# A change to a kernel

A Trainium2 kernel in raw Bass. Each change is traced through the code before it is run; then its result is given, and at the end why.

## The inputs

The reference program's inputs, by name, type and shape:

~~~text
x: float32 [16, 256, 512]
ctx_1024: float32 [16, 256, 512]
g_xattn: float32 [1]
g_ffn: float32 [1]
L0_xattn_igate_w: float32 [8, 1536]
L0_xattn_igate_b: float32 [8]
L0_xattn_fgate_w: float32 [8, 1536]
L0_xattn_fgate_b: float32 [8]
L0_xattn_ln_scale: float32 [512]
L0_ffn_router_w: float32 [16, 512]
L0_ffn_expert_gate: float32 [16, 512, 256]
L0_ffn_expert_up: float32 [16, 512, 256]
L0_ffn_expert_down: float32 [16, 256, 512]
L0_ffn_shared_gate: float32 [512, 512]
L0_ffn_shared_up: float32 [512, 512]
L0_ffn_shared_down: float32 [512, 512]
~~~

## The kernel

This version passes the check below. Parts that the changes do not touch are left out, as marked.

~~~python
from contextlib import ExitStack
import concourse.bass as bass
from concourse import mybir
F32 = mybir.dt.float32
F32R = mybir.dt.float32r
BF16 = mybir.dt.bfloat16
I32 = mybir.dt.int32
U32 = mybir.dt.uint32
ALU = mybir.AluOpType
ACT = mybir.ActivationFunctionType
AX_X = mybir.AxisListType.X
P = 128
B, S, D = 16, 256, 512
# ... lines 14 to 19 left out
T = B * S
# ... lines 21 to 38 left out
    def __init__(self, sem, per=1, start=0):
        self.sem, self.per, self.start = sem, per, start
    def upto(self, n, k=None):
        value = n * self.per + (self.per if k is None else k)
        if isinstance(value, int) and value <= 0:
            return 0
        return value + self.start
class Item:
    def __init__(self, i, offset):
        self.i, self.offset = i, offset
        self.n = i * 2 + offset
        self.half = i + offset // 2
        self.par = offset % 2
    def __add__(self, k):
        return Item(self.i, self.offset + k)
def flamingo_kernel(nc, x, ctx_in, g_xattn, g_ffn, igate_w, igate_b, fgate_w, fgate_b, ln_scale,
# ... lines 55 to 61 left out
    with ExitStack() as stack:
# ... lines 63 to 159 left out
        all_hot = sb("all_hot", [P, B, ST * TOPK, E], BF16)
        all_slot = sb("all_slot", [P, B, ST * TOPK])
        all_w = sb("all_w", [P, B, ST * TOPK])
# ... lines 163 to 174 left out
        y_slot_f = sb("y_slot_f", [P, B * ST * TOPK])
        y_slot = sb("y_slot", [P, B * ST * TOPK], U32)
# ... lines 177 to 198 left out
        x_in = [event(f"x_in{k}", 16) for k in range(2)]
        c_in = [event(f"c_in{k}", 16) for k in range(2)]
        v_made = event("v_made")
# ... lines 202 to 210 left out
        ctxT_made = event("ctxT_made", ST)
# ... lines 212 to 274 left out
        xt_lo_made = event("xt_lo_made")
        aT_hi_made = event("aT_hi_made")
        gu_made = event("gu_made")
        act_tanh_made = event("act_tanh_made")
        act_silu_made = event("act_silu_made")
        act_made = event("act_made")
        act_turned = event("act_turned")
        actT_made = event("actT_made")
        y_made = event("y_made", start=1)
        y_copied = event("y_copied")
        y_stored = [event(f"y_stored{k}", 16) for k in range(2)]
        y_at_made = event("y_at_made")
        y_got = [event(f"y_got{k}", 16 * TOPK) for k in range(4)]
        fin_step = event("fin_step")
        fin_made = event("fin_made")
        out_stored = [event(f"out_stored{k}", 16) for k in range(4)]
        N_SMALL = 8
        N_SHARED = 3
        def apart(eng):
            eng.sem_inc(stood.sem, 1)
        block = stack.enter_context(nc.Block())
        @block.sync
        def _(sp):
            def load_x(b):
                sp.dma_start(base_out[:, bass.ds(b.n * ST, ST), :],
                             x_tok[bass.ds(b.n, 1)].rearrange("a p j d -> (a p) j d")).then_inc(x_in[b.par].sem, 16)
            def load_ctx(b):
                sp.dma_start(cs_in[:, b.par, :, :], c_tok[bass.ds(b.n, 1)].rearrange("a p j d -> (a p) j d")
                             ).then_inc(c_in[b.par].sem, 16)
# ... lines 304 to 321 stand in the diff
            sp.wait_ge(pads_made.sem, pads_made.upto(0))
            with sp.Fori(0, E) as e:
                row = sp.value_load(pad_tab[0:1, bass.ds(e, 1)], min_val=0, max_val=DUMP - P)
                sp.dma_start(routed_x[bass.ds(row, P), :], zeros[:, :]).then_inc(padded.sem, 16)
            sp.dma_start(routed_x[DUMP:DUMP + P, :], zeros[:, :]).then_inc(padded.sem, 16)
            sp.wait_ge(tables_made.sem, tables_made.upto(0))
            for par in range(2):
                sp.wait_ge(scattered[par].sem, scattered[par].upto(B // 2 - 1))
            sp.wait_ge(padded.sem, padded.upto(E))
            for n in range(XRING - 1):
                load_tile(n, n)
            def store_tile(t, par):
                sp.wait_ge(y_copied.sem, y_copied.upto(t))
                apart(sp)
                sp.dma_start(routed_y[bass.ds(t * P, P), :], y_out[:, par, :]).then_inc(y_stored[par].sem, 16)
            def turn(n, k, ahead=True):
                if ahead:
                    sp.wait_ge(xt_turned.sem, xt_turned.upto(n - 1))
                    apart(sp)
                    load_tile(n + XRING - 1, (k + XRING - 1) % XRING)
                store_tile(n, k % 2)
            turn(0, 0)
            turn(1, 1)
            turn(2, 2)
            turn(3, 3)
            with sp.Fori(0, (TILES - 2 * XRING) // XRING) as i:
                for k in range(XRING):
                    turn(i * XRING + XRING + k, k)
            for n in range(TILES - XRING, TILES):
                turn(n, n % XRING, n + XRING - 1 < TILES)
            with sp.Fori(0, NT // 4) as i:
                for k in range(4):
                    n = i * 4 + k
                    sp.wait_ge(fin_made.sem, fin_made.upto(n))
                    sp.dma_start(out_tok[bass.ds(n * P, P), :], fin[k]).then_inc(out_stored[k].sem, 16)
            for k in range(4):
                sp.wait_ge(out_stored[k].sem, out_stored[k].upto(NT // 4 - 1))
        @block.gpsimd
        def _(pool):
# ... lines 361 to 404 left out
                    pool.dma_start(to, src).then_inc(expert_dma[k].sem, 16)
            def values(b):
                pool.wait_ge(c_in[b.par].sem, c_in[b.par].upto(b.half))
                pool.wait_ge(pv_made.sem, pv_made.upto(b.n - 2))
                apart(pool)
                g.tensor_copy(v_aug[:, b.par, :, :, 0:DH],
                              cs_in[:, b.par, :, :].rearrange("p j (h d) -> p j h d", h=NH)
                              ).then_inc(v_made.sem, 1)
            def scatter(b):
                pool.wait_ge(slots_made.sem, slots_made.upto(b.n))
                apart(pool)
                for j in range(ST):
                    for k in range(TOPK):
                        c = j * TOPK + k
                        pool.indirect_dma_start(
                            out=routed_x, in_=x2n[:, b.par, j, :], in_offset=None,
                            out_offset=bass.IndirectOffsetOnAxis(ap=slot_u[:, b.par, c:c + 1], axis=0),
                        ).then_inc(scattered[b.par].sem, 16)
            def rstd(b, made, var, to, told):
                pool.wait_ge(made.sem, made.upto(b.n))
                g.tensor_tensor(to[:, :], var[:, :], minus_half[:, :], ALU.pow).then_inc(told.sem, 1)
            def stats(b):
                rstd(b, ln_var_made, ln_var, ln_rstd, ln_rstd_made)
            def h_stats(b):
                rstd(b, h_var_made, h_var, h_rstd, h_rstd_made)
            def x2_stats(b):
                rstd(b, x2_var_made, x2_var, x2_rstd, x2_rstd_made)
            def keep(b, m):
                pool.wait_ge(sh_hi_made.sem, sh_hi_made.upto(b.n, m + 1))
# ... lines 434 to 471 stand in the diff
            for e in range(RING):
                load_expert(e, e)
            pool.wait_ge(sh_down_made.sem, sh_down_made.upto(B - 1))
            pool.wait_ge(expert_dma[1].sem, expert_dma[1].upto(0))
            g.tensor_tensor(w_ring[:, 1, 0, :], stage[1], one[:, :].to_broadcast([P, EW]), ALU.mult).then_inc(expert_hi_in.sem, 1)
            pool.wait_ge(expert_hi_in.sem, expert_hi_in.upto(0))
            pool.wait_ge(expert_in.sem, expert_in.upto(0))
            g.tensor_tensor(w_ring[:, 1, 1, :], stage[1], w_ring[:, 1, 0, :], ALU.subtract
                            ).then_inc(expert_in.sem, 1)
            load_expert(2, 0)
            pool.wait_ge(expert_in.sem, expert_in.upto(1))
            load_expert(3, 1)
            pool.wait_ge(tables_made.sem, tables_made.upto(0))
            def split_expert(e, k, lap):
                used = pool.value_load(first_tab[0:1, bass.ds(e - 1, 1)], min_val=0, max_val=TILES)
                pool.wait_ge(y_made.sem, used + y_made.start)
                apart(pool)
                pool.wait_ge(expert_dma[k].sem, expert_dma[k].upto(lap))
                apart(pool)
                g.tensor_tensor(w_ring[:, k, 0, :], stage[k], one[:, :].to_broadcast([P, EW]), ALU.mult).then_inc(expert_hi_in.sem, 1)
                pool.wait_ge(expert_hi_in.sem, expert_hi_in.upto(e - 1))
                apart(pool)
                g.tensor_tensor(w_ring[:, k, 1, :], stage[k], w_ring[:, k, 0, :], ALU.subtract
                                ).then_inc(expert_in.sem, 1)
            with pool.Fori(1, E // 2 - 1) as lap:
                for k in range(2):
                    split_expert(lap * 2 + k, k, lap)
                    pool.wait_ge(expert_in.sem, expert_in.upto(lap * 2 + k))
                    apart(pool)
# ... lines 501 to 505 left out
            def gather(n, k):
                pool.wait_ge(y_at_made.sem, y_at_made.upto(n))
                apart(pool)
# ... lines 509 to 515 left out
            with pool.Fori(1, NT // 4) as i:
# ... lines 517 to 520 left out
        def _(act):
# ... lines 522 to 541 left out
            def turn_ctx(b, j):
                act.wait_ge(ctx_turned.sem, ctx_turned.upto(b.n, j + 1))
                act.wait_ge(qk_made.sem, qk_made.upto(b.n - 2))
                turn_out(j, ctxT[:, b.par]).then_inc(ctxT_made.sem, 1)
# ... lines 546 to 571 left out
            def top(b):
                act.wait_ge(gap_made.sem, gap_made.upto(b.n))
                s.activation(gap_exp[:, :], gap[:, :], ACT.Exp).then_inc(gap_exp_made.sem, 1)
# ... lines 575 to 581 left out
                s.copy(sh_actT[:, 0, m, :], sh_act[:, m % 2, :]).then_inc(sh_hi_made.sem, 1)
            def split_shared():
                act.wait_ge(weights_in.sem, weights_in.upto(N_SHARED - 1))
                s.copy(sh_flat[:, 0, :], sh_in).then_inc(shared_hi_in.sem, 1)
            def step(t, front=True, attend=True, route=True, rest=True):
                F, A, G, H = t + 1, t, t + -1, t + -2
                if attend:
                    head(A, 0)
                if rest:
                    keep(H, 1)
                    shared(H, 2)
                if attend:
                    head(A, 1)
                if front:
                    turn_ctx(F, 0)
                if rest:
                    keep(H, 2)
                    shared(H, 3)
                if attend:
                    head(A, 2)
                if front:
                    turn_ctx(F, 1)
                if rest:
                    keep(H, 3)
                if attend:
                    head(A, 3)
                if front:
                    turn_x(F, 0)
                if attend:
# ... lines 611 to 616 stand in the diff
                    turn(G, 0)
                if attend:
                    head(A, 6)
                if route:
                    turn(G, 1)
                if attend:
                    head(A, 7)
                if front:
# ... lines 625 to 632 stand in the diff
            step(Item(0, -1), attend=False, route=False, rest=False)
            split_shared()
# ... lines 635 to 643 stand in the diff
            act.wait_ge(expert_dma[0].sem, expert_dma[0].upto(0))
            act.wait_ge(sh_down_made.sem, sh_down_made.upto(B - 1))
            s.copy(w_ring[:, 0, 0, :], stage[0]).then_inc(expert0_hi_in.sem, 1)
            def copy_x(t):
                act.wait_ge(xt_turned.sem, xt_turned.upto(t.n))
                s.copy(xtT[:, 0, t.par, :], bank[t.par][:, :]).then_inc(xtT_made.sem, 1)
            def tanh_gate(t):
                act.wait_ge(gu_made.sem, gu_made.upto(t.n))
                s.activation(act_t[:, t.par, :], bank[2 + t.par][:, 0:I], ACT.Tanh, scale=0.5
                             ).then_inc(act_tanh_made.sem, 1)
            def copy_y(t):
                act.wait_ge(y_made.sem, y_made.upto(t.n))
                act.wait_ge(y_stored[t.par].sem, y_stored[t.par].upto(t.half - 1))
                s.copy(y_out[:, t.par, :], bank[5 + t.par][:, :]).then_inc(y_copied.sem, 1)
            def expert_step(t, ahead2=True, ahead1=True):
                if ahead2:
                    copy_x(t + 2)
                if ahead1:
                    tanh_gate(t + 1)
                copy_y(t)
            copy_x(Item(0, 0))
            copy_x(Item(0, 1))
            tanh_gate(Item(0, 0))
            expert_step(Item(0, 0))
            expert_step(Item(0, 1))
            with act.Fori(0, (TILES - 4) // 2) as i:
                expert_step(Item(i, 2))
                expert_step(Item(i, 3))
            expert_step(Item(0, TILES - 2), ahead2=False)
            expert_step(Item(0, TILES - 1), ahead2=False, ahead1=False)
        @block.tensor
        def _(pe):
# ... lines 676 to 689 left out
            def turn(b, j, front):
# ... lines 691 to 694 left out
                else:
                    pe.wait_ge(xnT_made.sem, xnT_made.upto(B - 1))
                turn_tile(x2n[:, b.par, j, :]).then_inc(x2_turned.sem, 1)
            def turn_ctx(b, j):
                pe.wait_ge(c_in[b.par].sem, c_in[b.par].upto(b.half))
                pe.wait_ge(ctxT_made.sem, ctxT_made.upto(b.n, j))
# ... lines 701 to 704 left out
            def turn_x(b, j):
                pe.wait_ge(xn_made.sem, xn_made.upto(b.n, j + 1))
                pe.wait_ge(ctxT_made.sem, ctxT_made.upto(b.n))
                pe.wait_ge(xnT_made.sem, xnT_made.upto(b.n, j))
                turn_tile(xn[:, :]).then_inc(xn_turned.sem, 1)
            def gates_pe(b):
                pe.wait_ge(xnT_made.sem, xnT_made.upto(b.n))
                pe.wait_ge(ctxT_made.sem, ctxT_made.upto(b.n))
# ... lines 713 to 717 left out
            def columns(b, route):
# ... lines 719 to 723 left out
                apart(pe)
# ... lines 725 to 727 left out
            def head(b, h):
# ... lines 729 to 732 left out
                pe.wait_ge(ctxT_made.sem, ctxT_made.upto(b.n))
# ... lines 734 to 745 left out
            def pv(b, h):
                k = h % 2
                pe.wait_ge(c_made.sem, c_made.upto(b.n, h + 1))
                pe.wait_ge(v_made.sem, v_made.upto(b.n))
# ... lines 750 to 778 left out
            def logits_pe(b):
                pe.wait_ge(logit_row_made.sem, logit_row_made.upto(b.n))
                apart(pe)
# ... lines 782 to 807 left out
            def count_rows(b):
                pe.wait_ge(chosen_made.sem, chosen_made.upto(B - 1))
                pe.wait_ge(place_step.sem, place_step.upto(B - 1, 1))
                mm(SM[:, 0:E], ones_b[:, :], taken[:, B % 2, :], start=True, stop=True).then_inc(counts_made.sem, 1)
            def step(t, front=True, attend=True, route=True, rest=True):
                F, A, G, H = t + 1, t, t + -1, t + -2
                if attend:
                    head(A, 0)
                if rest:
                    shared(H, 2)
                if attend:
                    head(A, 1)
                    pv(A, 0)
                if front:
                    turn_ctx(F, 0)
                if rest:
                    shared(H, 3)
                if attend:
                    head(A, 2)
                    pv(A, 1)
                if front:
                    turn_ctx(F, 1)
                if rest:
                    shared_down(H, 0)
                if attend:
                    head(A, 3)
                if front:
                    turn_x(F, 0)
                if attend:
                    pv(A, 2)
                    head(A, 4)
                if front:
                    turn_x(F, 1)
                if attend:
                    pv(A, 3)
                if rest:
                    shared_down(H, 1)
                if front:
                    gates_pe(F)
                if attend:
                    head(A, 5)
                if route:
                    turn(G, 0, front)
                if attend:
                    pv(A, 4)
                    head(A, 6)
                if route:
                    turn(G, 1, front)
                if rest and route:
                    rank(H, front, attend)
                if attend:
                    pv(A, 5)
                    head(A, 7)
                if route:
                    router(G, front)
                    shared(G, 0)
                    logits_pe(G)
                if attend:
                    pv(A, 6)
                if route:
                    shared(G, 1)
                if route and not attend:
                    rank(G, front, attend)
                    count_rows(G)
                if front:
                    columns(F, route)
                if attend:
                    pv(A, 7)
            step(Item(0, -1), attend=False, route=False, rest=False)
# ... lines 877 to 885 stand in the diff
            tr(SM[0:1, 0:P], tile_info[:, 2:3], ident[:, :])
            tr(SM[0:1, P:2 * P], tile_info[:, 3:4], ident[:, :]).then_inc(tables_turned.sem, 1)
            step(Item(0, B + 1), front=False, attend=False, route=False)
            def turn_rows(n, t, k):
                pe.wait_ge(xt_in[k].sem, n)
                pe.wait_ge(xt_lo_made.sem, xt_lo_made.upto(t.n - 2))
                for c in range(DC):
                    last = tr(bank[t.par][:, c * P:(c + 1) * P], xt[:, k, c * P:(c + 1) * P], ident[:, :])
                last.then_inc(xt_turned.sem, 1)
            def expert_of(t):
                return pe.value_load(expert_tab[0:1, bass.ds(t.n, 1)], min_val=0, max_val=E - 1)
            def gate_up(t, e, slot):
                pe.wait_ge(expert_in.sem, e + 1)
                pe.wait_ge(xt_lo_made.sem, xt_lo_made.upto(t.n))
                pe.wait_ge(act_made.sem, act_made.upto(t.n - 2))
                for c in range(DC):
                    for p, (w_part, x_part) in enumerate(PARTS):
                        last = mm(bank[2 + t.par][:, :], xtT[:, x_part, t.par, c * P:(c + 1) * P],
                                  w_gu[:, bass.ds(slot, 1), w_part, c, :].rearrange("p a i -> p (a i)"),
                                  start=(c + p == 0), stop=(c == DC - 1 and p == 2))
                last.then_inc(gu_made.sem, 1)
            def turn_act(t):
                pe.wait_ge(act_made.sem, act_made.upto(t.n))
                pe.wait_ge(actT_made.sem, actT_made.upto(t.n - 1))
                for c in range(IC):
                    last = tr(bank[4][:, c * P:(c + 1) * P], act_a[:, t.par, c * P:(c + 1) * P], ident[:, :])
                last.then_inc(act_turned.sem, 1)
            def down(t):
                slot = pe.snap(expert_of(t) % RING)
# ... lines 915 to 940 left out
            with pe.Fori(0, (TILES - 4) // 4) as i:
# ... lines 942 to 946 left out
        def _(dve):
# ... lines 948 to 955 left out
            v.tensor_copy(router_wT[:, 0, :, 0:E], pe_w[:, 3 * DC:4 * DC, :]).then_inc(wT_copied.sem, 1)
            dve.wait_ge(wT_copied.sem, 4)
            v.tensor_tensor(router_wT[:, 1, :, 0:E], pe_w[:, 3 * DC:4 * DC, :], router_wT[:, 0, :, 0:E], ALU.subtract
                            ).then_inc(wT_copied.sem, 1)
            for k in range(2):
                both = gate_wT[:, DC:2 * DC, k * FG:k * FG + NH]
                v.tensor_tensor(both, pe_w[:, 2 * DC:3 * DC, k * NH:(k + 1) * NH], both, ALU.add
                                ).then_inc(wT_copied.sem, 1)
            dve.wait_ge(act_const.sem, 1)
            v.tensor_scalar(ln_row[:, :], ln_row[:, :], tanh_g[:, 0:1], None, ALU.mult
                            ).then_inc(wT_copied.sem, 1)
            dve.wait_ge(wT_copied.sem, 8)
            dve.wait_ge(pool_const.sem, POOL_CONSTS)
            def base_tile(b, j):
                return base_out[:, bass.ds(b.n * ST + j, 1), :].rearrange("p a d -> p (a d)")
            def stats(b):
                dve.wait_ge(x_in[b.par].sem, x_in[b.par].upto(b.half))
                apart(dve)
                for j in range(ST):
                    v.bn_stats(ln_stat[:, j, :], base_tile(b, j)).then_inc(ln_step.sem, 1)
                for j in range(ST):
                    dve.wait_ge(ln_step.sem, ln_step.upto(b.n, j + 1))
                    apart(dve)
                    v.bn_aggr(ln_mv[:, j, :], ln_stat[:, j, :]).then_inc(ln_step.sem, 1)
                dve.wait_ge(ln_step.sem, ln_step.upto(b.n))
                v.tensor_scalar(ln_var[:, :], ln_mv[:, :, 1], LN_EPS, None, ALU.add
                                ).then_inc(ln_var_made.sem, 1)
            def norm_front(b, j):
                dve.wait_ge(ln_rstd_made.sem, ln_rstd_made.upto(b.n))
# ... lines 985 to 991 stand in the diff
                    v.tensor_scalar(gates[rows, :], SM[rows, 0:S], gate_bias[rows, :], None, ALU.add
                                    ).then_inc(gates_read.sem, 1)
                dve.wait_ge(gates_read.sem, gates_read.upto(b.n))
                v.scalar_tensor_tensor(f_row[FG:, :], gates[FG:, :], -1.0, gates[FG:, :], ALU.mult, ALU.max
                                       ).then_inc(f_abs_made.sem, 1)
            def rows(b):
                dve.wait_ge(f_ln_made.sem, f_ln_made.upto(b.n))
                v.scalar_tensor_tensor(f_row[FG:, :], gates[FG:, :], 0.0, f_row[FG:, :],
                                       ALU.min, ALU.subtract).then_inc(row_step.sem, 1)
                dve.wait_ge(row_step.sem, row_step.upto(b.n, 1))
                v.tensor_tensor_scan(cum_row[:, :], one[FG:FG + NH, :].to_broadcast([NH, S]), f_row[FG:, :],
                                     0.0, ALU.mult, ALU.add).then_inc(row_step.sem, 1)
                dve.wait_ge(row_step.sem, row_step.upto(b.n, 2))
                v.tensor_tensor(key_max[0:NH, :], gates[0:NH, :], cum_row[:, :], ALU.subtract
                                ).then_inc(row_step.sem, 1)
                dve.wait_ge(row_step.sem, row_step.upto(b.n, 3))
                v.tensor_tensor_scan(max_row[:, :], key_max[0:NH, :], key_max[0:NH, :], -3.0e38,
                                     ALU.max, ALU.max).then_inc(row_step.sem, 1)
                dve.wait_ge(row_step.sem, row_step.upto(b.n, 4))
                v.tensor_tensor(key_max[FG:, :], max_row[:, :], cum_row[:, :], ALU.add
                                ).then_inc(row_step.sem, 1)
                dve.wait_ge(max_spread.sem, max_spread.upto(b.n - 2))
                v.tensor_copy(max_parts[0:NH, b.par, :], max_row[:, :]).then_inc(row_step.sem, 1)
                dve.wait_ge(row_step.sem, row_step.upto(b.n, 6))
                v.tensor_tensor(max_rest[:, :], max_row[:, :], max_parts[0:NH, b.par, :], ALU.subtract
                                ).then_inc(row_step.sem, 1)
                dve.wait_ge(row_step.sem, row_step.upto(b.n, 7))
                v.tensor_copy(max_mid[:, :], max_rest[:, :]).then_inc(row_step.sem, 1)
# ... lines 1020 to 1055 left out
            def h_stats(b):
                dve.wait_ge(heads_made.sem, heads_made.upto(b.n))
                apart(dve)
                for j in range(ST):
                    v.bn_stats(h_stat[:, j, :], heads[:, j, :]).then_inc(post_step.sem, 1)
                for j in range(ST):
                    dve.wait_ge(post_step.sem, post_step.upto(b.n, j + 1))
                    apart(dve)
# ... lines 1064 to 1077 left out
            def x2_stats(b):
                for j in range(ST):
                    dve.wait_ge(x2_made.sem, x2_made.upto(b.n, j + 1))
                    apart(dve)
                    v.bn_stats(x2_stat[:, j, :], base_tile(b, j)).then_inc(post_step.sem, 1)
                for j in range(ST):
                    dve.wait_ge(post_step.sem, post_step.upto(b.n, 3 * ST + j + 1))
                    apart(dve)
                    v.bn_aggr(x2_mv[:, j, :], x2_stat[:, j, :]).then_inc(post_step.sem, 1)
                dve.wait_ge(post_step.sem, post_step.upto(b.n))
                v.tensor_scalar(x2_var[:, :], x2_mv[:, :, 1], LN_EPS, None, ALU.add
                                ).then_inc(x2_var_made.sem, 1)
            def post_norm(b):
                dve.wait_ge(x2_rstd_made.sem, x2_rstd_made.upto(b.n))
                dve.wait_ge(scattered[b.par].sem, scattered[b.par].upto(b.half - 1))
# ... lines 1093 to 1102 left out
            def top(b):
                dve.wait_ge(logits_made.sem, logits_made.upto(b.n))
                apart(dve)
                for j in range(ST):
                    v.max(top8[:, j, :], logits[:, j, :]).then_inc(top_step.sem, 1)
                    dve.wait_ge(top_step.sem, top_step.upto(b.n, 2 * j + 1))
                    apart(dve)
                    v.max_index(top8_at[:, j, :], top8[:, j, :], logits[:, j, :]).then_inc(top_step.sem, 1)
                v.tensor_tensor(gap[:, :], top8[:, :, 1], top8[:, :, 0], ALU.subtract
                                ).then_inc(gap_made.sem, 1)
                dve.wait_ge(top_step.sem, top_step.upto(b.n, 2 * ST))
                v.tensor_copy(top_at[:, :, :], top8_at[:, :, 0:TOPK]).then_inc(top_step.sem, 1)
                dve.wait_ge(top_step.sem, top_step.upto(b.n, 2 * ST + 1))
                for j in range(ST):
                    for k in range(TOPK):
                        v.tensor_scalar(one_hot[:, j, k, :], expert_no[:, :], top_at[:, j, k:k + 1], None,
                                        ALU.is_equal).then_inc(hot_made.sem, 1)
                dve.wait_ge(hot_made.sem, hot_made.upto(b.n))
                v.tensor_tensor(chosen[:, :, :], one_hot[:, :, 0, :], one_hot[:, :, 1, :], ALU.add
                                ).then_inc(chosen_made.sem, 1)
                dve.wait_ge(chosen_made.sem, chosen_made.upto(b.n, 1))
                v.tensor_tensor(taken_mid[:, :], taken[:, b.par, :], chosen[:, 0, :], ALU.add
                                ).then_inc(chosen_made.sem, 1)
                dve.wait_ge(chosen_made.sem, chosen_made.upto(b.n, 2))
                dve.wait_ge(ranks_made.sem, ranks_made.upto(b.n - 1))
                v.tensor_tensor(taken[:, 1 - b.par, :], taken_mid[:, :], chosen[:, 1, :], ALU.add
                                ).then_inc(chosen_made.sem, 1)
                dve.wait_ge(gap_exp_made.sem, gap_exp_made.upto(b.n))
                v.tensor_scalar(gap_den[:, :], gap_exp[:, :], 1.0, None, ALU.add).then_inc(w_step.sem, 1)
                dve.wait_ge(w_step.sem, w_step.upto(b.n, 1))
                v.reciprocal(top_w[:, :, 0], gap_den[:, :]).then_inc(w_step.sem, 1)
                dve.wait_ge(w_step.sem, w_step.upto(b.n, 2))
                v.tensor_tensor(top_w[:, :, 1], top_w[:, :, 0], gap_exp[:, :], ALU.mult
                                ).then_inc(w_step.sem, 1)
                dve.wait_ge(w_step.sem, w_step.upto(b.n, 3))
                v.tensor_scalar(all_w[:, bass.ds(b.n, 1), :].rearrange("p a n -> p (a n)"),
                                top_w[:, :, :].rearrange("p j k -> p (j k)"), tanh_g[:, 1:2], None,
                                ALU.mult).then_inc(route_kept.sem, 1)
                v.tensor_copy(all_hot[:, bass.ds(b.n, 1)].rearrange("p a n e -> p (a n e)"),
                              one_hot[:, :, :, :].rearrange("p j k e -> p (j k e)")
                              ).then_inc(route_kept.sem, 1)
            def rank(b):
# ... lines 1145 to 1155 left out
                dve.wait_ge(scattered[b.par].sem, scattered[b.par].upto(b.half - 1))
# ... lines 1157 to 1160 left out
                dve.wait_ge(sh_tanh_made.sem, sh_tanh_made.upto(b.n, m + 1))
                dve.wait_ge(sh_lo_made.sem, sh_lo_made.upto(b.n, m - 1))
                v.scalar_tensor_tensor(sh_act[:, m % 2, :], silu_t[:, :], 1.0, GU[m][:, 0:S], ALU.add, ALU.mult
                                       ).then_inc(sh_silu_made.sem, 1)
                dve.wait_ge(sh_silu_made.sem, sh_silu_made.upto(b.n, m + 1))
                v.scalar_tensor_tensor(sh_act[:, m % 2, :], sh_act[:, m % 2, :], 0.5, GU[m][:, S:2 * S],
                                       ALU.mult, ALU.mult).then_inc(sh_act_made.sem, 1)
            def turn(b, j):
                dve.wait_ge(x2nT_made.sem, x2nT_made.upto(b.n, j + 1))
                own = x2nT[:, :, :, j * P:(j + 1) * P]
                v.tensor_tensor(own[:, 1], TP[:, :].rearrange("p (c t) -> p c t", c=DC), own[:, 0], ALU.subtract
                                ).then_inc(x2lo_made.sem, 1)
            def split_shared():
                dve.wait_ge(shared_hi_in.sem, shared_hi_in.upto(0))
                v.tensor_tensor(sh_flat[:, 1, :], sh_in, sh_flat[:, 0, :], ALU.subtract
                                ).then_inc(shared_in.sem, 1)
            def shared_down(b, j):
                dve.wait_ge(sh_down_made.sem, sh_down_made.upto(b.n, j + 1))
                v.scalar_tensor_tensor(base_tile(b, j), FF[:, :], tanh_g[:, 1:2], base_tile(b, j),
                                       ALU.mult, ALU.add
                                       ).then_inc(base_made.sem, 1)
            steps = [0]
            def then(ins):
                steps[0] += 1
                ins.then_inc(table_step.sem, 1)
                dve.wait_ge(table_step.sem, steps[0])
            def count_rows(b):
                then(v.memset(zeros, 0.0))
                dve.wait_ge(counts_made.sem, counts_made.upto(0))
# ... lines 1190 to 1197 stand in the diff
                    h_stats(G)
                if rest:
                    shared(H, 2)
                if attend:
# ... lines 1202 to 1209 stand in the diff
                    head(A, 2)
                if front:
                    norm_front(F, 0)
                if route:
                    x2_add(G)
                if attend:
                    out_pair(A, 0)
                if rest:
                    shared_down(H, 0)
                if attend:
# ... lines 1220 to 1239 stand in the diff
                    turn(G, 1)
                if rest and route:
                    rank(H)
                if attend:
                    head(A, 7)
                    out_pair(A, 2)
                if route:
                    router(G)
                if front:
                    rows(F)
# ... lines 1250 to 1256 stand in the diff
                    count_rows(G)
                if front:
# ... lines 1259 to 1274 stand in the diff
            then(v.tensor_copy(tiles_f[:, :], tiles_i[:, :]))
            then(v.tensor_tensor_scan(tile_end[:, :], tiles_f[:, :], zeros[:, 0:E], 0.0, ALU.add, ALU.add))
            then(v.tensor_tensor(tile_first[:, :], tile_end[:, :], tiles_f[:, :], ALU.subtract))
            then(v.tensor_scalar(ended[:, :], tile_end[:, :], part_no[:, 0:1], None, ALU.is_le))
            then(v.tensor_reduce(tile_info[:, 0:1], ended[:, :], AX_X, ALU.add))
            then(v.tensor_tensor(ended_at[:, :], ended[:, :], tile_end[:, :], ALU.mult))
            then(v.tensor_reduce(tile_info[:, 1:2], ended_at[:, :], AX_X, ALU.max))
            then(v.tensor_tensor(tile_info[:, 1:2], part_no[:, 0:1], tile_info[:, 1:2], ALU.subtract))
            then(v.tensor_scalar(tile_info[:, 1:2], tile_info[:, 1:2], float(P), None, ALU.mult))
            then(v.tensor_scalar(tile_info[:, 2:3], tile_info[:, 0:1], float(CAP), tile_info[:, 1:2],
                                 ALU.mult, ALU.add))
            then(v.tensor_scalar(tile_info[:, 2:3], tile_info[:, 2:3], float(DUMP), None, ALU.min))
            then(v.tensor_scalar(tile_info[:, 3:4], tile_info[:, 0:1], float(E - 1), None, ALU.min))
            assert steps[0] == TABLE_STEPS
            v.tensor_copy(first_tab[:, :], tile_first[0:1, :])
# ... lines 1290 to 1296 stand in the diff
            def silu(t):
                dve.wait_ge(act_tanh_made.sem, act_tanh_made.upto(t.n))
                v.scalar_tensor_tensor(act_g[:, t.par, :], act_t[:, t.par, :], 1.0,
                                       bank[2 + t.par][:, 0:I], ALU.add, ALU.mult
                                       ).then_inc(act_silu_made.sem, 1)
                dve.wait_ge(act_silu_made.sem, act_silu_made.upto(t.n))
                v.scalar_tensor_tensor(act_a[:, t.par, :], act_g[:, t.par, :], 0.5,
                                       bank[2 + t.par][:, I:2 * I], ALU.mult, ALU.mult
                                       ).then_inc(act_made.sem, 1)
            def copy_actT(t):
                dve.wait_ge(act_turned.sem, act_turned.upto(t.n))
                dve.wait_ge(y_made.sem, y_made.upto(t.n - 2))
                v.tensor_copy(act_aT[:, 0, t.par, :], bank[4][:, 0:I]).then_inc(aT_hi_made.sem, 1)
                dve.wait_ge(aT_hi_made.sem, aT_hi_made.upto(t.n))
                v.tensor_tensor(act_aT[:, 1, t.par, :], bank[4][:, 0:I], act_aT[:, 0, t.par, :], ALU.subtract
                                ).then_inc(actT_made.sem, 1)
            def rest_x(t):
                dve.wait_ge(xtT_made.sem, xtT_made.upto(t.n))
                v.tensor_tensor(xtT[:, 1, t.par, :], bank[t.par][:, :], xtT[:, 0, t.par, :], ALU.subtract
                                ).then_inc(xt_lo_made.sem, 1)
            def expert_step(t, ahead2=True, ahead1=True):
                copy_actT(t)
                if ahead2:
                    rest_x(t + 2)
                if ahead1:
                    silu(t + 1)
            rest_x(Item(0, 0))
            rest_x(Item(0, 1))
            silu(Item(0, 0))
# ... lines 1326 to 1330 left out
            then(v.tensor_tensor(hot_shift, hot, shift[:, :].unsqueeze(1).to_broadcast([P, B * ST * TOPK, E]),
# ... lines 1332 to 1336 left out
            with dve.Fori(0, (TILES - 4) // 2) as i:
# ... lines 1338 to 1344 left out
            def combine(lap, k, more=True):
# ... lines 1346 to 1354 left out
                if more:
# ... lines 1356 to 1361 left out
            with dve.Fori(1, NT // 4 - 1) as i:
                for k in range(4):
                    combine(i, k)
            for k in range(4):
                combine(NT // 4 - 1, k, more=False)
# ... lines 1367 to 1371 left out
_OUTS = [((B, S, D), 'float32')]
# ... lines 1373 to 1390 left out
~~~

## The check

Each version is built for the chip and then run in the instruction-level simulator with its race detector on. The run must end, and the outputs must be finite and agree with the reference within bounds. A version can fail by a data race, a semaphore race, a deadlock, NaN or inf, wrong values, a read of memory that it has not written, or a refusal by the build. The simulator fills memory that was never written with NaN and refuses most reads of bytes that still belong to an earlier tile.

## Change 1, to the kernel above

~~~diff
--- before.py
+++ after.py
@@ -304,18 +304,25 @@
             for n in range(2):
                 load_x(Item(0, n))
                 load_ctx(Item(0, n))
+            for n in range(2, 4):
+                sp.wait_ge(x_in[n % 2].sem, x_in[n % 2].upto(0))
+                load_x(Item(0, n))
             sp.wait_ge(shared_in.sem, shared_in.upto(0))
-            with sp.Fori(0, (B - 2) // 2) as i:
+            def load_next(b, more=True):
+                sp.wait_ge(ctxT_made.sem, ctxT_made.upto(b.n - 2))
+                apart(sp)
+                sp.wait_ge(v_made.sem, v_made.upto(b.n - 2))
+                apart(sp)
+                load_ctx(b)
+                if more:
+                    sp.wait_ge(x_in[b.par].sem, x_in[b.par].upto(b.half))
+                    apart(sp)
+                    load_x(b + 2)
+            with sp.Fori(0, (B - 4) // 2) as i:
                 for u in range(2):
-                    b = Item(i, 2 + u)
-                    sp.wait_ge(ctxT_made.sem, ctxT_made.upto(b.n - 2))
-                    apart(sp)
-                    sp.wait_ge(v_made.sem, v_made.upto(b.n - 2))
-                    apart(sp)
-                    load_ctx(b)
-                    sp.wait_ge(x_in[b.par].sem, x_in[b.par].upto(b.half - 1))
-                    apart(sp)
-                    load_x(b)
+                    load_next(Item(i, 2 + u))
+            for n in range(B - 2, B):
+                load_next(Item(0, n), more=False)
             def load_tile(n, k):
                 row = sp.value_load(row_tab[0:1, bass.ds(n, 1)], min_val=0, max_val=DUMP)
                 sp.dma_start(xt[:, k, :], routed_x[bass.ds(row, P), :]).then_inc(xt_in[k].sem, 16)
@@ -434,38 +441,40 @@
                 apart(pool)
                 g.tensor_tensor(sh_actT[:, 1, m, :], sh_act[:, m % 2, :], sh_actT[:, 0, m, :], ALU.subtract
                                 ).then_inc(sh_lo_made.sem, 1)
-            def step(t, front=True, attend=True, route=True, rest=True):
-                F, A, G, H = t + 1, t, t + -1, t + -2
+            def step(t, ahead=True, front=True, attend=True, route=True, rest=True):
+                N, F, A, G, H = t + 2, t + 1, t, t + -1, t + -2
                 if rest:
                     keep(H, 1)
                 if route:
                     h_stats(G)
                 if rest:
                     keep(H, 2)
-                if front:
-                    stats(F)
-                if rest:
                     keep(H, 3)
+                if route:
+                    x2_stats(G)
                 if front:
                     values(F)
-                if route:
-                    x2_stats(G)
+                if ahead:
+                    stats(N)
                 if rest and route:
                     scatter(H)
                 if route:
                     keep(G, 0)
                 if route and not attend:
                     scatter(G)
+            stats(Item(0, 0))
             step(Item(0, -1), attend=False, route=False, rest=False)
             step(Item(0, 0), route=False, rest=False)
             step(Item(0, 1), rest=False)
             step(Item(0, 2))
-            with pool.Fori(0, (B - 4) // 2) as i:
+            with pool.Fori(0, (B - 6) // 2) as i:
                 step(Item(i, 3))
                 step(Item(i, 4))
-            step(Item(0, B - 1), front=False)
-            step(Item(0, B), front=False, attend=False)
-            step(Item(0, B + 1), front=False, attend=False, route=False)
+            step(Item(0, B - 3))
+            step(Item(0, B - 2), ahead=False)
+            step(Item(0, B - 1), ahead=False, front=False)
+            step(Item(0, B), ahead=False, front=False, attend=False)
+            step(Item(0, B + 1), ahead=False, front=False, attend=False, route=False)
             pool.wait_ge(qk_made.sem, qk_made.upto(B - 1))
             pool.wait_ge(pv_made.sem, pv_made.upto(B - 1))
             pool.wait_ge(x2_made.sem, x2_made.upto(B - 1))
@@ -611,6 +620,8 @@
                     head(A, 4)
                 if front:
                     turn_x(F, 1)
+                if rest and route:
+                    top(H)
                 if attend:
                     head(A, 5)
                 if route:
@@ -625,8 +636,10 @@
                     log_gates(F)
                 if route:
                     shared(G, 0)
+                if route and not attend:
+                    top(G)
+                if route:
                     keep(G, 0)
-                    top(G)
                     shared(G, 1)
                 if front:
                     columns(F)
@@ -635,9 +648,11 @@
             step(Item(0, 0), route=False, rest=False)
             step(Item(0, 1), rest=False)
             step(Item(0, 2))
-            with act.Fori(0, (B - 4) // 2) as i:
+            with act.Fori(0, (B - 6) // 2) as i:
                 step(Item(i, 3))
                 step(Item(i, 4))
+            step(Item(0, B - 3))
+            step(Item(0, B - 2))
             step(Item(0, B - 1), front=False)
             step(Item(0, B), front=False, attend=False)
             step(Item(0, B + 1), front=False, attend=False, route=False)
@@ -877,9 +892,11 @@
             step(Item(0, 0), route=False, rest=False)
             step(Item(0, 1), rest=False)
             step(Item(0, 2))
-            with pe.Fori(0, (B - 4) // 2) as i:
+            with pe.Fori(0, (B - 6) // 2) as i:
                 step(Item(i, 3))
                 step(Item(i, 4))
+            step(Item(0, B - 3))
+            step(Item(0, B - 2))
             step(Item(0, B - 1), front=False)
             step(Item(0, B), front=False, attend=False)
             pe.wait_ge(table_step.sem, TABLE_STEPS)
@@ -985,7 +1002,7 @@
                 dve.wait_ge(xn_turned.sem, xn_turned.upto(b.n, j))
                 v.tensor_scalar(xn[:, :], base_tile(b, j), ln_mv[:, j, 0:1], ln_rstd[:, j:j + 1],
                                 ALU.subtract, ALU.mult).then_inc(xn_made.sem, 1)
-            def gates_dve(b):
+            def read_gates(b):
                 dve.wait_ge(gates_made.sem, gates_made.upto(b.n))
                 for k in range(2):
                     rows = slice(k * FG, k * FG + NH)
@@ -1190,8 +1207,8 @@
                 then(v.tensor_copy(count[:, :], SM[:, 0:E]))
                 then(v.tensor_tensor(pad_f[:, :], count[:, :], expert_row[:, :], ALU.add))
                 v.tensor_copy(pad_tab[:, :], pad_f[0:1, :]).then_inc(pads_made.sem, 1)
-            def step(t, front=True, attend=True, route=True, rest=True):
-                F, A, G, H = t + 1, t, t + -1, t + -2
+            def step(t, ahead=True, front=True, attend=True, route=True, rest=True):
+                N, F, A, G, H = t + 2, t + 1, t, t + -1, t + -2
                 if attend:
                     head(A, 0)
                 if route:
@@ -1202,8 +1219,6 @@
                     head(A, 1)
                 if route:
                     center(G)
-                if front:
-                    stats(F)
                 if rest:
                     shared(H, 3)
                 if attend:
@@ -1220,20 +1235,25 @@
                     head(A, 3)
                 if front:
                     norm_front(F, 1)
+                if route:
+                    x2_stats(G)
                 if attend:
                     head(A, 4)
                     out_pair(A, 1)
-                if route:
-                    x2_stats(G)
+                if ahead:
+                    stats(N)
+                if route:
                     post_norm(G)
+                if rest and route:
+                    top(H)
                 if rest:
                     shared_down(H, 1)
-                if front:
-                    gates_dve(F)
                 if attend:
                     head(A, 5)
                 if route:
                     turn(G, 0)
+                if front:
+                    read_gates(F)
                 if attend:
                     head(A, 6)
                 if route:
@@ -1250,7 +1270,9 @@
                 if route:
                     shared(G, 0)
                     keep_logits(G)
+                if route and not attend:
                     top(G)
+                if route:
                     shared(G, 1)
                 if route and not attend:
                     rank(G)
@@ -1259,16 +1281,19 @@
                     columns(F)
                 if attend:
                     out_pair(A, 3)
+            stats(Item(0, 0))
             step(Item(0, -1), attend=False, route=False, rest=False)
             step(Item(0, 0), route=False, rest=False)
             split_shared()
             step(Item(0, 1), rest=False)
             step(Item(0, 2))
-            with dve.Fori(0, (B - 4) // 2) as i:
+            with dve.Fori(0, (B - 6) // 2) as i:
                 step(Item(i, 3))
                 step(Item(i, 4))
-            step(Item(0, B - 1), front=False)
-            step(Item(0, B), front=False, attend=False)
+            step(Item(0, B - 3))
+            step(Item(0, B - 2), ahead=False)
+            step(Item(0, B - 1), ahead=False, front=False)
+            step(Item(0, B), ahead=False, front=False, attend=False)
             then(v.tensor_scalar(count_i[:, :], count[:, :], float(P - 1), None, ALU.add))
             then(v.tensor_scalar(tiles_i[:, :], count_i[:, :], P.bit_length() - 1, None,
                                  ALU.arith_shift_right))
@@ -1290,7 +1315,7 @@
             dve.wait_ge(tables_turned.sem, tables_turned.upto(0))
             v.tensor_copy(row_tab[:, :], SM[0:1, 0:P])
             v.tensor_copy(expert_tab[:, :], SM[0:1, P:2 * P]).then_inc(tables_made.sem, 1)
-            step(Item(0, B + 1), front=False, attend=False, route=False)
+            step(Item(0, B + 1), ahead=False, front=False, attend=False, route=False)
             dve.wait_ge(expert0_hi_in.sem, expert0_hi_in.upto(0))
             v.tensor_tensor(w_ring[:, 0, 1, :], stage[0], w_ring[:, 0, 0, :], ALU.subtract
                             ).then_inc(expert_in.sem, 1)
~~~

### Trace

1. Hunks in order.
 - SP: x tiles 2 and 3 load before the `shared_in` wait; the loop loads ctx `b` and x `b + 2`, 6 trips, with two peeled tails. Touches `base_out`, `cs_in`, `x_in`, `c_in`.
 - Pool: `stats` runs for `N = t + 2`; `x2_stats(G)` moves before `values(F)`; the loop has 5 trips. Touches `ln_rstd`, `x2_rstd`, `v_aug`.
 - ACT: `top(H)` after `turn_x(F, 1)`; `top(G)` only in the drain step; loop peeled. Touches `gap`, `gap_exp`.
 - PE: loop peeled only.
 - DVE: `gates_dve` becomes `read_gates`, after `turn(G, 0)`; `stats(N)`, `x2_stats(G)` and `top(H)` move; loop peeled. Touches `ln_*`, `x2_*`, `SM`, `gates` and the routing tiles.

2. Trip counts. `(B - 6) // 2` is 5, so t = 3..12 on four engines, then 13, 14, 15, 16 and on some 17. Pool and DVE: `ahead` is true for t = -1..13, giving `stats` 1..15, and `stats(Item(0, 0))` gives 0. All 16 tiles occur once, in the same order on both engines. PE and ACT run 13 and 14 as full steps, matching what `front` is elsewhere. `Item(0, 13)` has par 1 and half 6, as the loop would give. The counts agree.

3. SP loads. Preamble: x 0, 1, then x 2 after `x_in[0]` reaches 16, x 3 after `x_in[1]` reaches 16. Loop `(B - 4) // 2` = 6 trips: b = 2..13. For b = 2, half is 1, the wait is for 32, then x 4. For b = 13, half is 6, the wait is for 112, then x 15 (`Item(5, 3) + 2`, n = 15). Then ctx 14, 15 with `more=False`. Every x and ctx tile is loaded once.

4. Can increments of two x loads fill one wait? The Trainium skill's DMA page warns that two DMAs in flight on one semaphore make intermediate values meaningless. Each new load of a parity is issued only after the previous one's full 16 arrived (`x_in[b.par].upto(b.half)` before `load_x(b + 2)`), so the DVE wait `x_in[b.par].upto(b.half)` can be met only by its own load. For ctx, `load_ctx(b)` follows `ctxT_made` and `v_made` of b - 2, which both follow `c_in` of b - 2. No semaphore ambiguity.

5. Does `stats(N)` starve at the start? DVE step 0 calls `stats(2)` before `split_shared()`, which raises `shared_in`. Were x 2 still behind `shared_in`, this would be a cycle; the preload of x 2 removes it. Step 1 needs x 3, preloaded, and ctx 2 for `turn_ctx(2)`, loaded after `shared_in`, which DVE gives after step 0. Step 2 needs x 4: `load_next(2)` waits for `ctxT_made` and `v_made` of 0 only. In a middle step t, x t + 2 comes in `load_next(t)`, which waits on tile t - 2. No cycle.

6. What did the `shared_in` wait protect? Ctx 2 goes to `cs_in` parity 0, already covered by `ctxT_made` and `v_made`, so the wait suggests that `sh_in` lies in later tiles of `base_out`. If it covered x tile 2 or 3, the preload would overwrite it before `split_shared` reads it. The definition of `sh_in` is left out. Printed lines show only that x 4 and up stay behind the wait; nothing printed puts `sh_in` on tiles 2 or 3. This remains a residual risk, not a finding.

7. Single-buffered `ln_stat`, `ln_mv`, `ln_var`, `ln_rstd`. In step t DVE runs `norm_front(F, 0)`, `norm_front(F, 1)`, then `stats(N)`.
 - `ln_mv` of F is last read in `norm_front(F, 1)`, ahead of the `bn_aggr` of N in the DVE queue; DVE is strict FIFO, and `bn_aggr` follows an `ln_step` wait on a `bn_stats` issued later than that read.
 - `ln_var` of F is read by Pool before `ln_rstd_made(F)`, which `norm_front(F)` waited for, so overwriting it is ordered.
 - Pool overwrites `ln_rstd` only after `ln_var_made(N)`, later than the DVE reads.
 - First use: `stats(0)`, `norm_front(0, ..)`, `stats(1)`. Last: `stats(15)` at t = 13, read at t = 14.
 The read-after-write direction is held by `dve.wait_ge(ln_rstd_made.sem, ln_rstd_made.upto(b.n))`.

8. Pool order against DVE. Pool: keep(H,1), h_stats(G), keep(H,2), keep(H,3), x2_stats(G), values(F), stats(N), scatter(H), keep(G,0). DVE produces h variance, shared(H,3), x2 variance, ln variance of N, then rank's slots, in that same order. `post_norm(G)` waits for `x2_rstd_made(G)` after DVE has issued `stats(N)`; Pool's `x2_stats` stands before `stats(N)` and needs nothing later from DVE. `values(F)` between them waits for `c_in(F)` and `pv_made(F - 2)`, work of the previous step. `v_made(F)` is first needed by `pv` in the next step. No cycle.

9. `x2_stats(G)` on DVE needs both `x2_made`, from `x2_add(G)` earlier in the step. The `post_step` offset `3 * ST + j + 1` stays valid because `h_stats(G)`, `center(G)`, `x2_add(G)` and `x2_stats(G)` keep their relative order.

10. `top(H)`, ACT against DVE. DVE `top(H)` stands after `post_norm(G)` and waits for `gap_exp_made(H)`. ACT has head(A,0..4) and turn_x(F,1) before its `top(H)`. PE reaches `turn_x(F, 1)` after `head(A, 4)`, and it needs `xn_made(F, 2)`, which DVE gave in `norm_front(F, 1)`. DVE's own head(A,4) is earlier too. ACT's `turn(G, 0)`, which needs `post_norm(G)`, comes after `top(H)`. So ACT can always arrive.

11. Routing buffers. Tile b now has `keep_logits(b)` at t = b + 1 and `top(b)` at t = b + 2, ahead of `keep_logits(b + 1)` at the end of that step, so `logits` is read first, and `top(b)` waits on `top_step` for its own reads. `rank(b - 1)` ran at t = b + 1 and `rank(b)` follows `top(b)`, so the sequence rank(b-1), top(b), rank(b) is kept for `one_hot`, `chosen`, `top8_at`. `taken[:, 1 - b.par, :]` still waits for `ranks_made(b.n - 1)`, outside the drain step a PE rank of the step before.

12. Ends. t = 1 has `rest=False`, no top; t = 2 does top(0), rank(0). At t = 16: top(14), rank(14), `keep_logits(15)`, top(15), rank(15), count. Both engines run those two tops in that order. ACT places `top(G)` before `keep(G, 0)`; DVE's shared(G,0) precedes its top(G), and shared(G,1) follows, so neither blocks the other. PE logits(15) precede both. At t = 17 `route` is false and no top occurs. No tile is lost.

13. `read_gates(F)` later: does PE wait for it too soon? PE after `gates_pe(F)`: head(A,5), turn(G,0), pv(A,4), head(A,6), turn(G,1), rank(H). DVE reaches `read_gates` after head(A,5) and turn(G,0), so only a `gates_read` wait inside PE's head(A,5) or turn(G,0) would block. The printed `else` of `turn` is `xnT_made.upto(B - 1)`, which concerns the transpose bank; lines 691 to 694 are left out. ACT `log_gates(F)` comes after head(A,7), well later.

14. Does `SM` get overwritten before `read_gates(F)`? On PE the next printed users of the bank are rank(H), `router(G, front)`, `logits_pe(G)` and `columns(F)`. PE's `turn(G, 1)` and the DVE router come after DVE's `read_gates` in DVE order, and `logits_pe` waits for `logit_row_made`. The opening waits of `rank` and of PE's `router` are left out; their SM writes have to be ordered after DVE's `read_gates(F)` somewhere. The order on PE is unchanged.

15. Names: `gates_dve` is renamed and its only printed call with it. New operands: none; all instructions existed before. SBUF size is unchanged.

16. Weighing. No cycle or lost count is visible. The riskiest new access is the preload of x 2 and 3 ahead of `shared_in`; on the printed lines its completion is closed by the DVE wait on `x_in`, while overlap with `sh_in` cannot be seen. The riskiest reordering, `ln_rstd`, closes by `ln_var_made` after `norm_front(F, 1)`. The forecast is a pass, with a data race on the preload as the main alternative.

Verdict before the run: it passes the check (chance of passing: 72 in 100).

### Result

The version passed the check.

## Why change 1 passed

A near version deadlocked:

~~~text
DeadlockException: Deadlock detected!
simulate(): machine quiescent with 8 timeline(s) still parked — deadlock:
  Core 0: DVE waits for SP, SP waits for DVE.
  The program has branches, so an instruction said to be still to come may never run.
  Core 0: DVE is stuck at I-6330 (EventSemaphore, just before kernel.py:985): x_in0 (Sem107) is 16 and must be >= 32. SP I-95 (DMACopy, kernel.py:299) would add 16, but comes 11 instructions after I-58, where SP is stuck.
  Core 0: SP is stuck at I-58 (RegisterMove, just after kernel.py:302): shared_in (Sem149) is 0 and must be >= 1. DVE I-6404 (TensorTensor, kernel.py:1185) would add 1, but comes 42 instructions after I-6330, where DVE is stuck.
[cut]
~~~

From that version to this one:

~~~diff
--- before.py
+++ after.py
@@ -305,16 +305,23 @@
                 load_x(Item(0, n))
                 load_ctx(Item(0, n))
+            for n in range(2, 4):
+                sp.wait_ge(x_in[n % 2].sem, x_in[n % 2].upto(0))
+                load_x(Item(0, n))
             sp.wait_ge(shared_in.sem, shared_in.upto(0))
-            with sp.Fori(0, (B - 2) // 2) as i:
+            def load_next(b, more=True):
+                sp.wait_ge(ctxT_made.sem, ctxT_made.upto(b.n - 2))
+                apart(sp)
+                sp.wait_ge(v_made.sem, v_made.upto(b.n - 2))
+                apart(sp)
+                load_ctx(b)
+                if more:
+                    sp.wait_ge(x_in[b.par].sem, x_in[b.par].upto(b.half))
+                    apart(sp)
+                    load_x(b + 2)
+            with sp.Fori(0, (B - 4) // 2) as i:
                 for u in range(2):
-                    b = Item(i, 2 + u)
-                    sp.wait_ge(ctxT_made.sem, ctxT_made.upto(b.n - 2))
-                    apart(sp)
-                    sp.wait_ge(v_made.sem, v_made.upto(b.n - 2))
-                    apart(sp)
-                    load_ctx(b)
-                    sp.wait_ge(x_in[b.par].sem, x_in[b.par].upto(b.half - 1))
-                    apart(sp)
-                    load_x(b)
+                    load_next(Item(i, 2 + u))
+            for n in range(B - 2, B):
+                load_next(Item(0, n), more=False)
             def load_tile(n, k):
                 row = sp.value_load(row_tab[0:1, bass.ds(n, 1)], min_val=0, max_val=DUMP)
~~~

The change could most easily have broken at DVE's early `stats(N)`. DVE now runs `stats(Item(0, 0))`, then step -1 with `stats` of tile 1, then step 0 with `stats` of tile 2, and only then `split_shared()`, whose last instruction raises `shared_in`. Tile 2 needs `x_in[0]` at `upto(1)`, which is 32.

In the near version SP issued only x tiles 0 and 1 before `sp.wait_ge(shared_in.sem, shared_in.upto(0))`. The message shows the cycle: DVE stuck with x_in0 at 16, needing 32; SP stuck at I-58 with shared_in at 0, needing 1; the DVE increment comes 42 instructions after the stuck one.

The passing version puts `for n in range(2, 4):` with `load_x(Item(0, n))` ahead of that wait, so x 2 and x 3 depend only on `x_in` reaching 16. In the loop, `load_x(b + 2)` keeps two tiles ahead: step 2 needs x 4, which `load_next` issues for b = 2 after waits on tile 0's `ctxT_made` and `v_made` and on x 2 itself, `x_in[0]` at 32.

The deciding rule comes from the code and the message: an increment placed behind a wait on the waiter's own later instruction never arrives.

The trace in hindsight. The forecast was right. Step 5 decided it: it named the cycle the near version ran into ("Were x 2 still behind `shared_in`, this would be a cycle") and the preload that removes it. Step 16 ranked the overlap with `sh_in` as riskiest instead. No step's conclusion is false, but some details are not exact. Step 2 gives t = 17 to "some" engines, while all four print `step(Item(0, B + 1), ...)`. Step 5's "only" leaves out the wait of `load_next(2)` on `x_in[0]` at 32, which step 3 had named and which SP's own preload meets. Step 14 puts PE's `turn(G, 1)` "in DVE order", though only DVE's own `turn(G, 1)` stands behind `read_gates` there. Recounted: 5 trips of the four engines' loops, 6 of SP's, x loads 2 + 2 + 12 = 16, waits of 32 and 112 at b = 2 and 13. Steps 6, 13 and 14 rested on left-out lines (where `sh_in` lies, the openings of PE's `turn`, `rank` and `router`); the pass settles those doubts for the simulator only, and a chip was not run.

To carry over. When a consumer's work is moved earlier by one tile, check that the load feeding it is not queued behind a wait that the same consumer releases only later.
